# A change to a kernel

A Trainium2 kernel in raw Bass. Each change is traced through the code before it is run; then its result is given, and at the end why.

## The inputs

From the reference program:

~~~python
kernel_name = 'mk_decoder_postln_d2_seqx_r4_c6d460'
~~~

The reference program's inputs, by name, type and shape:

~~~text
x: float32 [4, 512, 512]
ctx_1024: float32 [4, 512, 256]
L0_attn_q_w: float32 [512, 512]
L0_attn_q_b: float32 [512]
L0_attn_k_w: float32 [512, 512]
L0_attn_k_b: float32 [512]
L0_attn_v_w: float32 [512, 512]
L0_attn_v_b: float32 [512]
L0_attn_o_w: float32 [512, 512]
L0_attn_o_b: float32 [512]
L0_xattn_in_proj_w: float32 [512, 256]
L0_xattn_conv_w: float32 [512, 1, 4]
L0_xattn_conv_b: float32 [512]
L0_xattn_x_proj_w: float32 [48, 512]
L0_xattn_dt_proj_w: float32 [512, 16]
L0_xattn_dt_proj_b: float32 [512]
L0_xattn_A_log: float32 [512, 16]
L0_xattn_D: float32 [512]
L0_ffn_w_fc: float32 [1280, 512]
L0_ffn_w_proj: float32 [512, 1280]
L1_attn_weight_qkv: float32 [768, 512]
L1_attn_weight_proj: float32 [512, 512]
L1_xattn_Wq: float32 [512, 2048]
L1_xattn_Wk: float32 [256, 2048]
L1_xattn_Wv: float32 [256, 2048]
L1_xattn_Wo: float32 [2048, 512]
L1_xattn_gq: float32 [128]
L1_xattn_gk: float32 [128]
L1_ffn_lut: float32 [16]
L1_ffn_gate_idx: int32 [1376, 512]
L1_ffn_up_idx: int32 [1376, 512]
L1_ffn_down_idx: int32 [512, 1376]
~~~

## The kernel

This version passes the check below. Parts that the changes do not touch are left out, as marked.

~~~python
from contextlib import ExitStack
import numpy as np
import concourse.bass as bass
from concourse import mybir
F32 = mybir.dt.float32
F32R = mybir.dt.float32r
I32 = mybir.dt.int32
U32 = mybir.dt.uint32
ALU = mybir.AluOpType
ACT = mybir.ActivationFunctionType
AX = mybir.AxisListType
P = 128
B, S, D = 4, 512, 512
KD = D // P
NT = S // P
# ... lines 16 to 23 left out
KVH, QPK = 4, 4
# ... lines 25 to 40 left out
START = 1
STORED0 = 16
def after(c, per, k):
    return c * per + k
# ... lines 45 to 48 left out
        self.nc, self.at = nc, at
    def __call__(self, name, shape, dt=F32):
        t = self.nc.alloc_sbuf_tensor_at(name, shape, dt, offset=self.at)
        size = 4
        for n in shape[1:]:
            size *= n
        self.at += (size + 31) // 32 * 32
        return t
def build(nc, io, stages=5):
    x_in, out = io["x"], io["out"]
    bc_dram = nc.dram_tensor("bc_dram", [B, 2, NST, S], F32).ap()
    w_dram = nc.dram_tensor("w_dram", [NIDX], F32).ap()
    wq_dram = nc.dram_tensor("wq_dram", [XH, P, 2 * KD * P], F32).ap()
    wkv_dram = nc.dram_tensor("wkv_dram", [XH // 4, 2, P, 2 * KC * 4 * XD], F32).ap()
    kept = [nc.dram_tensor(f"x{n}_dram", [B, S, D], F32).ap() for n in range(1, 6)]
    with ExitStack() as ctx:
        sems = []
        def sem(name):
            sems.append(ctx.enter_context(nc.semaphore(name)))
            return sems[-1]
        bank = [ctx.enter_context(nc.psum_tensor(f"bank{i}", [P, 512], F32)) for i in range(8)]
        sb = Space(nc, 16512)
        ident = sb("ident", [P, P])
        ones = sb("ones", [P, P])
        blockmask = sb("blockmask", [P, P])
        hmask = sb("hmask", [P, 4, H0])
        hexp = sb("hexp", [H0, D])
        xc = sb("xc", [P, 2, NT, D])
        xT_at = sb.at
        xT = sb("xT", [P, KD, S])
        xo = sb("xo", [P, NT, D])
# ... lines 80 to 86 stand in the diff
        passed = sem("passed")
        ones_set = sem("ones_set")
        x_loaded = [sem("x_loaded0"), sem("x_loaded1")]
        ln_sum = sem("ln_sum")
        ln_stats = sem("ln_stats")
# ... lines 92 to 97 stand in the diff
        a_done = sem("a_done")
        v_full = sem("v_full")
        stage_loaded = [sem(f"stage_loaded{n}") for n in range(5)]
        down_loaded = [sem(f"down_loaded{n}") for n in range(4)]
        TILES4 = {}
        def list4(*names):
            for name in names:
                TILES4[name] = len(TILES4)
        list4(*[("k", 0, t) for t in range(NT)], *[("v", 0, t) for t in range(NT)], *[("x", k) for k in range(KD)],
              ("q", 0), ("kT", 0))
        for hh in range(XH):
            if hh + 1 < XH:
                list4(("q", hh + 1))
            if hh:
                list4(("o", hh - 1))
            if hh % 4 == 1 and hh // 4 < 3:
                list4(*[("v", hh // 4 + 1, t) for t in range(NT)])
            if hh + 1 < XH:
                list4(("kT", hh + 1))
            list4(*[("pT", hh, k) for k in range(NT)])
            if hh % 4 == 2 and hh // 4 < 3:
                list4(*[("k", hh // 4 + 1, t) for t in range(NT)])
        list4(("o", XH - 1))
        USES = {}
        def list0(*names):
            for name in names:
                USES[name] = len(USES)
        list0(*[("in", 0, n) for n in range(KI)], *[("x", 0, k) for k in range(KD)], ("xdbl", 0),
              *[("dt", 0, n) for n in range(KI)], ("v", 0, 0), ("v", 0, 1), ("v", 0, 2))
        for c in range(B):
            more = c + 1 < B
# ... lines 129 to 177 left out
            for b in range(1, B):
                list3(("at", c, b))
                if c + 1 < B:
                    list3(*[("qkv", c + 1, b - 1, n) for n in range(2)])
            if c + 1 < B:
                list3(*[("qkv", c + 1, B - 1, n) for n in range(2)])
        PER_A = [0, 4 + KF0, 16, len(TILES4), 4 + KF1]
        RING = [2, 4, 4, 3, 4]
        PER_V = [0, 4, 4, 4 * XH + 4, KF1 + 4]
        PER_T = [8, 4, 4, 4, 4]
        A0, V0, T0 = ([sum(per[:n]) * B for n in range(6)] for per in (PER_A, PER_V, PER_T))
        L0 = [16 * n for n in (16, 2, 2, 2, 2)]
        def x_count(n, i):
            return 16 * (n * B // 2 + i + 1)
        def hold(eng):
            eng.sem_inc(passed, 1)
        def ln_first(dve, T, k, free, psum, x, scalar=None):
            dve.wait_ge(ln_out, START + free)
            if scalar is None:
                dve.tensor_tensor(rsum[:, k, :], psum, x, ALU.add).then_inc(ln_sum, 1)
            else:
                dve.scalar_tensor_tensor(rsum[:, k, :], psum, scalar, x, ALU.mult, ALU.add)\
                    .then_inc(ln_sum, 1)
            dve.wait_ge(ln_sum, START + T + 1)
            dve.bn_stats(st6[:, k, 0:6], rsum[:, k, :]).then_inc(ln_stats, 1)
            dve.wait_ge(ln_stats, START + T + 1)
            hold(dve)
            dve.bn_aggr(mv[:, k, :], st6[:, k, 0:6]).then_inc(ln_moments, 1)
        def ln_pool(pool, T, k):
            pool.wait_ge(ln_moments, START + T + 1)
            hold(pool)
# ... lines 209 to 214 stand in the diff
                              ALU.subtract, ALU.mult).then_inc(ln_out, 1)
        s1 = Space(nc, shared_end)
        wq = s1("wq", [P, KD, D]); wk = s1("wk", [P, KD, D])
        wv = s1("wv", [P, KD, D]); wo = s1("wo", [P, KD, D])
        w_in = s1("w_in", [P, KC, DI])
        w_xp = s1("w_xp", [P, KI, DTR + 2 * NST])
        w_dt = s1("w_dt", [DTR, DI])
        qb = s1("qb", [P, KD]); qbn = s1("qbn", [P, KD])
        rows = s1("rows", [6, D], F32R); pick = s1("pick", [6, 3, P], F32R); parts = s1("parts", [6, 4])
        diagD = s1("diagD", [P, KI, P])
        cw = s1("cw", [P, KI, KW]); cb = s1("cb", [P, KI])
        dtb = s1("dtb", [P, KI]); Dc = s1("Dc", [P, KI])
        A = s1("A", [P, KI, NST])
        ctxT = s1("ctxT", [P, KC, S])
        u = s1("u", [P, KI, S]); dt = s1("dt", [P, 2, KI, S]); du = s1("du", [P, KI, S])
        Bb = s1("Bb", [P, 2, 2, S]); Cb = s1("Cb", [P, 2, 2, S])
        h = s1("h", [P, HR, 2, S]); yacc = s1("yacc", [P, KI, S])
        xdbl = s1("xdbl", [DTR + 2 * NST, S])
        qp = s1("qp", [P, KD, S])
        kp = s1("kp", [P, NT, D])
        va = s1("va", [P, NT, 4, P + 2])
        kvb = s1("kvb", [P, 4, P]); ksb = s1("ksb", [P, 4, H0])
        zr = s1("zr", [H0, S]); zT = s1("zT", [P, NT, H0])
        er = s1("er", [P, 2, 2, S])
        x1 = xo
        rows_in = zr
        e_t = yacc
        one_e = kp
        ctx_loaded = sem("ctx_loaded"); w_in_loaded = sem("w_in_loaded"); columns_loaded = sem("columns_loaded")
        dt_loaded = sem("dt_loaded"); wq_loaded = sem("wq_loaded"); wv_loaded = sem("wv_loaded"); wk_loaded = sem("wk_loaded")
        wo0_loaded = sem("wo0_loaded"); rows_loaded = sem("rows_loaded"); ident_loaded = sem("ident_loaded")
# ... lines 246 to 269 left out
        hr = s2("hr", [P, 2, S]); h2 = s2("h2", [P, 2, S])
        x_hi = s2("x_hi", [P, KD, S], F32R); x_lo = s2("x_lo", [P, KD, S], F32R)
        tneg = Space(nc, s2.at)("tneg", [P, KD * F0])
        s2h = Space(nc, shared_end)
        h_hi = s2h("h_hi", [P, KF0, S], F32R); h_lo = s2h("h_lo", [P, KF0, S], F32R)
# ... lines 275 to 285 left out
        at3T = s3("at3T", [P, KD, S])
# ... lines 287 to 297 left out
        oT = s4("oT", [P, XH, S]); woh = s4("woh", [P, 2, D])
# ... lines 299 to 302 left out
        w_hi3 = Space(nc, s4.at)("w_hi3", [P, 2, D], F32R); q4 = s4("q4", [P, 2, S])
        sq = s4("sq", [P, S])
        w_lo3 = Space(nc, s4.at)("w_lo3", [P, 2, D], F32R); kr = s4("kr", [P, 2, S])
        rq = s4("rq", [P, 2, 2, 4]); kss = s4("kss", [P, NT, 4])
        o_hi3 = Space(nc, s4.at)("o_hi3", [P, 2, S], F32R); o_lo3 = Space(nc, s4.at + 2 * 4 * S)("o_lo3", [P, 2, S], F32R)
        p4 = s4("p4", [P, NT, S]); pT = s4("pT", [P, NT, S])
# ... lines 309 to 312 left out
        ctx4 = s4("ctx4", [P, KC, S]); g2 = s4("g2", [P, 4]); lut = s4("lut_sb", [P, LUT])
        ctx_hi = s4("ctx_hi", [P, KC, S], F32R); ctx_lo = s4("ctx_lo", [P, KC, S], F32R)
        x_hi3 = Space(nc, xT_at)("x_hi3", [P, KD, S], F32R); x_lo3 = s4("x_lo3", [P, KD, S], F32R)
# ... lines 316 to 340 left out
        y_hi = Space(nc, xT_at)("y_hi", [P, KD, S], F32R); y_lo = s5("y_lo", [P, KD, S], F32R)
        w_rounded = sem("w_rounded"); gate_split = sem("gate_split"); up_split = sem("up_split"); y_split = sem("y_split")
        sg = s5("sg", [P, 2, S]); h5 = s5("h5", [P, 2, S])
        h5_hi = s5("h5_hi", [P, HR5, S], F32R); h5_lo = s5("h5_lo", [P, HR5, S], F32R)
# ... lines 345 to 363 left out
        def _(sp):
            def load_chunk(n, c, p, view):
                if n in (1, 4):
                    sp.wait_ge(stored, STORED0 + 16 * (n - 1) * B + 16 * (c + 1))
                sp.wait_ge(ln_sum, START + T0[n] + after(c, PER_T[n], -PER_T[n]))
                sp.dma_start(xc[:, p, :, :], view(kept[n - 1], c)).then_inc(x_loaded[p], 16)
            def weights(n, dst, src):
                sp.dma_start(dst[:], src.rearrange("(k p) n -> p k n", p=P)).then_inc(stage_loaded[n], 16)
# ... lines 372 to 374 left out
            def load_w(dst, name, loaded):
                sp.dma_start(dst[:], io[name].rearrange("(k p) n -> p k n", p=P)).then_inc(loaded, 16)
# ... lines 377 to 382 left out
            for dst, name in ((qb, "q_b"), (cb, "conv_b"), (dtb, "dt_b"), (Dc, "D")):
                sp.dma_start(dst[:], io[name]).then_inc(columns_loaded, 16)
# ... lines 385 to 393 left out
            for dst, name in ((blockmask, "c_block"), (hmask, "c_hmask")):
                sp.dma_start(dst[:], io[name]).then_inc(consts_in, 16)
            load_w(wq, "wq", wq_loaded)
            load_w(wo, "wo", wo0_loaded)
            for c in range(B):
# ... lines 399 to 406 left out
                hold(sp)
# ... lines 408 to 422 left out
            if stages >= 3:
                sp.wait_ge(stored, STORED0 + 32 * B)
                for c in range(B):
                    load_chunk(2, c, c % 2, places_of)
            if stages >= 4:
# ... lines 428 to 487 left out
                for c in range(B):
                    for p in (c % 2,):
                        sp.wait_ge(stored, STORED0 + 48 * B)
# ... lines 491 to 534 left out
            sp.wait_ge(stored, STORED0 + 16 * B * stages)
        @block.tensor
        def _(pe):
            def group(dst, pairs, inc=None):
                for k, (l, r) in enumerate(pairs):
                    m = pe.matmul(dst, l, r, start=(k == 0), stop=(k == len(pairs) - 1))
# ... lines 541 to 555 left out
            def use(*name):
                k = USES[name]
                for last, n in USES.items():
                    if n == k - 2:
                        pe.wait_ge(*FREED[last])
# ... lines 561 to 595 left out
            def keys_values(c, n, gs):
# ... lines 597 to 600 left out
                for a, g in enumerate(gs):
                    dst = d[:, a * (P + 2):(a + 1) * (P + 2)]
                    group(dst, [(kp[:, t, g * P:(g + 1) * P], va[:, t, g, :]) for t in range(NT)], bank_full if g in (2, 3) else None)
# ... lines 604 to 655 left out
            pe.wait_ge(stored, STORED0)
# ... lines 657 to 793 left out
            if stages >= 4:
# ... lines 795 to 801 left out
                for c in range(B):
                    for i, p in ((c // 2, c % 2),):
# ... lines 804 to 807 left out
                        def three4(dst, pairs, inc):
                            for n, (l, r) in enumerate(pairs):
                                m = pe.matmul(dst, l, r, start=(n == 0), stop=(n == len(pairs) - 1))
# ... lines 811 to 929 left out
            if stages >= 5:
                def three(c, dst, w_hi, w_lo, f0, fw, inc):
                    for k in range(KD):
                        pe.wait_ge(a_done, START + A0[4] + after(c, PER_A[4], k + 1))
                        pe.matmul(dst, w_hi[:, k, f0:f0 + fw], y_hi[:, k, :], start=(k == 0), stop=False)
                        pe.matmul(dst, w_lo[:, k, f0:f0 + fw], y_hi[:, k, :], start=False, stop=False)
                    for k in range(KD):
                        pe.wait_ge(y_split, START + after(c, KD, k + 1))
                        m = pe.matmul(dst, w_hi[:, k, f0:f0 + fw], y_lo[:, k, :], start=False, stop=(k == KD - 1))
# ... lines 939 to 976 left out
        def _(act):
# ... lines 978 to 980 left out
            def bring(dst, src, **more):
                act.activation(dst, src, ACT.Copy, **more).then_inc(a_done, 1)
# ... lines 983 to 992 left out
            def exp_relu(j, name, bias, minus):
                d, free = full(*name)
                act.wait_ge(qk_ready, START + max(0, j - 1))
                act.activation(er[:, j % 2, 0, :], d[:, :], ACT.Relu, scale=-1.0, bias=minus).then_inc(neg_ready, 1)
                act.activation(er[:, j % 2, 1, :], d[:, :], ACT.Relu, bias=bias).then_inc(free, 1)
                act.wait_ge(neg_ready, START + j + 1)
                act.activation(er[:, j % 2, 0, :], er[:, j % 2, 0, :], ACT.Exp, scale=-1.0).then_inc(e_ready, 1)
            def query(c, n):
                exp_relu(8 * c + 4 + n, ("q", c, n), qb[:, n:n + 1], qbn[:, n:n + 1])
            def key(c, t):
                exp_relu(8 * c + t, ("k", c, t), 0.0, 0.0)
            def value(c, t):
                d, free = full("v", c, t)
                act.activation(va[:, t, :, 0:P], d[:, :].rearrange("p (g e) -> p g e", g=4), ACT.Copy).then_inc(free, 1)
            def gate_u(c):
                for et in range(KI):
                    act.wait_ge(*FREED["in", c, et])
                    act.activation(u[:, et, :], u[:, et, :], ACT.Silu, bias=cb[:, et:et + 1]).then_inc(u_ready, 1)
            def copy_xdbl(c):
                d, free = full("xdbl", c)
                act.wait_ge(xdbl_stored, START + 16 * c)
                act.activation(xdbl[:, :], d[0:DTR + 2 * NST, :], ACT.Copy).then_inc(free, 1)
                act.wait_ge(*FREED["xdbl", c])
                act.sem_inc(xdbl_copied, 1)
                act.dma_start(bc_dram[bass.ds(c, 1), :, :, :].rearrange("a e n s -> (a e n) s"),
                              xdbl[DTR:DTR + 2 * NST, :]).then_inc(xdbl_stored, 16)
            def relu_abs(c, et):
                d, free = full("dt", c, et)
                act.activation(dt[:, c % 2, et, :], d[:, :], ACT.Relu, bias=dtb[:, et:et + 1])
                act.activation(e_t[:, et, :], d[:, :], ACT.Abs, bias=dtb[:, et:et + 1]).then_inc(free, 1)
            def exp_pair(c, m):
                act.wait_ge(*FREED["dt", c, 2 * m])
                act.wait_ge(*FREED["dt", c, 2 * m + 1])
                act.activation(e_t[:, 2 * m:2 * m + 2, :], e_t[:, 2 * m:2 * m + 2, :], ACT.Exp, scale=-1.0).then_inc(sp_e, 1)
            def plus_one(c, m):
                act.wait_ge(sp_e, START + after(c, 2, m + 1))
                act.activation(one_e[:, 2 * m:2 * m + 2, :], e_t[:, 2 * m:2 * m + 2, :], ACT.Identity, bias=1.0).then_inc(sp_p, 1)
# ... lines 1030 to 1035 stand in the diff
                    act.wait_ge(dt_ready, START + after(c + 1, 2, 2))
                for m in range(2):
                    act.activation(yacc[:, 2 * m:2 * m + 2, :], x1[:, 2 * m:2 * m + 2, :], ACT.Silu).then_inc(silu_ready, 1)
            for k in range(KD):
                turned(0, k)
            gate_u(0)
            act.wait_ge(rows_loaded, START + 48)
            act.activation(rows[:, :], rows_in[0:6, :], ACT.Copy).then_inc(rows_hi, 1)
            copy_xdbl(0)
            for et in range(KI):
                relu_abs(0, et)
            for m in range(2):
                exp_pair(0, m)
            for m in range(2):
                plus_one(0, m)
            logs(0)
            value(0, 0)
            value(0, 1)
            for c in range(B):
                more = c + 1 < B
                for U in range(NU):
                    w, et = unit_of(U)
                    if w == 0:
                        act.wait_ge(dt_ready, START + after(c, 2, et // 2 + 1))
                    for n in range(2):
                        G = 2 * (c * NU + U) + n
                        act.wait_ge(scanned, START + max(0, G - 1))
                        act.activation(bank[2 + n][:, :], dt[:, c % 2, et, :], ACT.Exp,
                                       scale=A[:, et, 2 * w + n:2 * w + n + 1]).then_inc(dA_ready, 1)
                        if n == 0:
                            if U == 0:
                                value(c, 2)
                            if U == 1:
                                value(c, 3)
                            if U == 16 and more:
                                turned(c + 1, 0)
                            if U == 18 and more:
                                turned(c + 1, 1)
                            if U == 20:
                                d, free = full("zt", c)
                                act.activation(zr[:, :], d[0:H0, :], ACT.Copy).then_inc(free, 1)
                                if more:
                                    turned(c + 1, 3)
                            if U in (20, 21) and more:
                                relu_abs(c + 1, 2 * U - 40)
                            if U in (22, 23):
                                act.wait_ge(qk_ready, START + after(c, 8, 8))
                                for g in (2 * U - 44, 2 * U - 43):
                                    d, free = full("spread", c, g)
                                    act.activation(er[:, g // 2, g % 2, :], d[:, :], ACT.Copy).then_inc(free, 1)
# ... lines 1086 to 1091 stand in the diff
                                key(c, U - 4)
                            if U == 8:
                                key(c, 3)
                            if U in (10, 12, 14):
                                query(c, (U - 10) // 2)
                            if U == 15:
                                query(c, 3)
                            if U == 13 and more:
                                gate_u(c + 1)
                            if U == 18 and more:
                                copy_xdbl(c + 1)
                                turned(c + 1, 2)
                            if U in (20, 21) and more:
                                relu_abs(c + 1, 2 * U - 39)
                            if U in (22, 23) and more:
                                exp_pair(c + 1, U - 22)
                            if U == 24 and more:
                                plus_one(c + 1, 1)
                            if U == 26 and more:
                                logs(c + 1)
                            if U == 31:
                                if more:
                                    value(c + 1, 0)
                                    value(c + 1, 1)
                                gate_x1(c)
            if stages >= 2:
                act.wait_ge(y_added, START + after(B, NU, 0))
                act.wait_ge(fc_loaded, START + 16)
                act.activation(wabs[:, :], w1[:, :, :].rearrange("p k n -> p (k n)"), ACT.Abs, accum_out=am[:, 0, 0:1])\
                    .then_inc(abs_sum, 1)
                act.wait_ge(abs_sum, START + 1)
# ... lines 1123 to 1131 left out
                for c in range(B):
                    for p in (c % 2,):
# ... lines 1134 to 1136 left out
                        for f in range(KF0):
                            d = filled(1, c, 4 + f)
                            act.wait_ge(h2_ready, START + after(c, KF0, max(0, f - 1)))
                            act.activation(hr[:, f % 2, :], d[:, :], ACT.Relu, scale=am[:, 1, 0:1]).then_inc(a_done, 1)
# ... lines 1141 to 1145 left out
            if stages >= 3:
                act.wait_ge(a_full, START + A0[2])
                for dst, name in ((wqkv, "wqkv"), (wpr, "wpr")):
                    act.dma_start(dst[:], io[name].rearrange("(k p) n -> p k n", p=P)).then_inc(stage_loaded[2], 16)
# ... lines 1150 to 1163 left out
                def exps(c, b):
                    s = sce[:, b * H0:(b + 1) * H0, 0:b + 1]
                    act.wait_ge(sm_sub, START + after(c, B, b + 1))
                    act.activation(s, s, ACT.Exp, scale=float(HD) ** -0.5).then_inc(sm_exp, 1)
# ... lines 1168 to 1197 left out
            if stages >= 4:
                act.wait_ge(stage_loaded[3], START + L0[3])
                for c in range(B):
                    for p in (c % 2,):
# ... lines 1202 to 1216 left out
                        def turned_keys(hh):
                            act.wait_ge(g2_ready, START + 1)
                            bring(kr[:, hh % 2, :], got("kT", hh), scale=g2[:, 2:3])
                        def exps(hh):
                            for t in range(NT):
                                act.wait_ge(nmax_ready, START + after(c, 4 * XH, 4 * hh + t + 1))
                                act.activation(p4[:, t, :], bank[4 + t][:, :], ACT.Exp, bias=sm4[:, 4 + t:5 + t],
                                               scale=rq[:, hh % 2, 1, t:t + 1], accum_out=sm4[:, 8 + t:9 + t]).then_inc(p_exp, 1)
# ... lines 1225 to 1336 left out
        def _(dve):
            def norms(n, c, psum_of, x_of, dst_of, k0, v0, scalar=None, between=()):
# ... lines 1339 to 1341 left out
                def last(t):
                    ln_last(dve, T0[n] + after(c, PER_T[n], k0 + t), t % 2, dst_of(t))
# ... lines 1344 to 1346 left out
                for t in range(1, NT):
                    first(t)
                    last(t - 1)
                last(NT - 1)
# ... lines 1351 to 1354 left out
            dve.tensor_scalar(A[:, :, :], A[:, :, :], -1.0, None, ALU.mult).then_inc(A_neg, 1)
            dve.tensor_scalar(qbn[:, :], qb[:, :], -1.0, None, ALU.mult).then_inc(A_neg, 1)
# ... lines 1357 to 1359 left out
            def conv(c, et):
                d, free = full("in", c, et)
                dve.wait_ge(du_ready, START + after(c, KI, 0))
                dve.tensor_scalar(u[:, et, :], d[:, :], cw[:, et, KW - 1:KW], None, ALU.mult).then_inc(conv_step, 1)
                for j in range(KW - 2, -1, -1):
                    late = KW - 1 - j
                    dve.wait_ge(conv_step, START + after(c, 3 * KI, 3 * et + late))
                    dve.scalar_tensor_tensor(u[:, et, late:], d[:, 0:S - late], cw[:, et, j:j + 1], u[:, et, late:],
                                             ALU.mult, ALU.add).then_inc(conv_step if j else free, 1)
            def elu(j, dst):
                dve.wait_ge(e_ready, START + j + 1)
                dve.tensor_tensor(dst, er[:, j % 2, 0, :], er[:, j % 2, 1, :], ALU.add).then_inc(qk_ready, 1)
# ... lines 1372 to 1388 left out
                    dve.tensor_tensor(dt[:, c % 2, two, :], dt[:, c % 2, two, :], e_t[:, two, :], ALU.add).then_inc(dt_ready, 1)
            def unit(c, U):
                w, et = unit_of(U)
                G, W = c * NU + U, c * NW + w
                s = G % HR
                dve.wait_ge(dBu_ready, START + G + 1)
                for n in range(2):
                    dve.wait_ge(dA_ready, START + 2 * G + n + 1)
                    dve.tensor_tensor_scan(h[:, s, n, :], bank[2 + n][:, :], h[:, s, n, :], 0.0,
                                           ALU.mult, ALU.add).then_inc(scanned, 1)
                if et == 0:
                    dve.wait_ge(c_loaded[w % 2], START + 16 * (W // 2 + 1))
                dve.wait_ge(scanned, START + 2 * G + 2)
                dve.tensor_tensor(h[:, s, :, :], h[:, s, :, :], Cb[:, w % 2, :, :], ALU.mult).then_inc(hC_ready, 1)
            def key_value(c, g):
                d, free = full("kv", c, g // 3)
                a = g % 3 * (P + 2)
                dve.tensor_tensor(kvb[:, g, :], d[:, a:a + P], blockmask[:, :], ALU.mult).then_inc(kv_masked, 1)
                m = dve.tensor_tensor(ksb[:, g, :], hmask[:, g, :], d[:, a + P:a + P + 1].to_broadcast([P, H0]), ALU.mult)
                if g >= 2:
                    m.then_inc(free, 1)
            def normalise(c):
                d, free = full("z", c)
                zf = zT[:, :, :].rearrange("p t n -> p (t n)")
                dve.tensor_scalar(zf, d[:, 0:NT * H0], 1e-6, None, ALU.add).then_inc(free, 1)
                dve.wait_ge(*FREED["z", c])
                dve.reciprocal(zf, zf).then_inc(z_ready, 1)
            def attended(c, g):
                d, free = full("at", c, g)
                dve.wait_ge(*FREED["spread", c, g])
                dve.tensor_tensor(er[:, g // 2, g % 2, :], d[:, :], er[:, g // 2, g % 2, :], ALU.mult).then_inc(free, 1)
# ... lines 1420 to 1428 stand in the diff
                    dve.wait_ge(silu_ready, START + after(c, 2, et // 2 + 1))
                    dve.tensor_tensor(yacc[:, et, :], bank[4 + et][:, :], yacc[:, et, :], ALU.mult).then_inc(y_gated, 1)
            def first_gated(c, t):
                d, _ = full("yt", c, t)
                ln_first(dve, after(c, 8, 4 + t), t % 2, after(c, 8, 4 + max(0, t - 1)), d[:, :], x1[:, t, :])
            def last_gated(c, t):
                ln_last(dve, after(c, 8, 4 + t), t % 2, xo[:, t, :])
            for et in range(KI):
                conv(0, et)
            dve.wait_ge(ident_loaded, START + 16)
            dve.tensor_reduce(parts[:, 0:1], ident[0:6, 1:6:2], AX.X, ALU.add).then_inc(parts_set, 1)
            dve.tensor_reduce(parts[:, 1:4], ident[0:6, 0:6].rearrange("p (j e) -> p j e", e=2), AX.X, ALU.add).then_inc(parts_set, 1)
            dve.wait_ge(parts_set, START + 2)
            dve.tensor_scalar(parts[:, 0:1], parts[:, 0:1], -1.0, None, ALU.mult).then_inc(parts_set, 1)
            for j in range(3):
                dve.tensor_scalar(pick[:, j, :], ones[0:6, :], parts[:, 1 + j:2 + j], None, ALU.mult)
            for et in range(KI):
                dve.tensor_scalar(diagD[:, et, :], ident[:, :], Dc[:, et:et + 1], None, ALU.mult).then_inc(D_ready, 1)
            dve.wait_ge(parts_set, START + 3)
            dve.wait_ge(rows_hi, START + 1)
            dve.scalar_tensor_tensor(rows[:, :], rows[:, :], parts[:, 0:1], rows_in[0:6, :], ALU.mult, ALU.add).then_inc(rows_ready, 1)
            dve.wait_ge(consts_in, START + 32)
            for m in range(2):
                minus_rest(0, m)
            logs_rest(0)
            add_relu(0)
            for c in range(B):
                more = c + 1 < B
                for U in range(NU):
                    unit(c, U)
                    if U == 0 and c:
                        gated(c - 1)
# ... lines 1461 to 1475 stand in the diff
                        key(c, U - 4)
                    if U == 8:
                        key(c, 3)
                    if U in (5, 7, 9, 11) and more:
                        conv(c + 1, (U - 5) // 2)
                    if U in (10, 12, 14):
                        query(c, (U - 10) // 2)
                    if U == 15:
                        query(c, 3)
                    if U == 15:
                        for g in range(3):
                            key_value(c, g)
                    if U == 16:
                        key_value(c, 3)
                    if U == 18:
                        normalise(c)
                    if U in (23, 24):
                        attended(c, 2 * U - 46)
                        attended(c, 2 * U - 45)
                    if U == 24 and more:
                        minus_rest(c + 1, 0)
                        minus_rest(c + 1, 1)
                    if U == 27 and more:
                        logs_rest(c + 1)
                    if U == 28 and more:
# ... lines 1501 to 1508 stand in the diff
                first_gated(B - 1, t)
                last_gated(B - 1, t - 1)
            last_gated(B - 1, NT - 1)
            if stages >= 2:
                def x_rest(c):
                    for k in range(KD):
                        dve.wait_ge(a_done, START + A0[1] + after(c, PER_A[1], k + 1))
                        dve.tensor_tensor(x_lo[:, k, :], bank[k][:, :], x_hi[:, k, :], ALU.subtract).then_inc(x_split, 1)
                dve.wait_ge(abs_all, START + 1)
                dve.tensor_scalar(am[:, 1, 0:2], bank[6][:, 0:2], 1.0 / (D * F0), 1e-5, ALU.mult, ALU.max).then_inc(thr_set, 1)
                dve.wait_ge(thr_set, START + 1)
                dve.tensor_scalar(am[:, 1, 2:4], am[:, 1, 0:2], 0.7, None, ALU.mult).then_inc(thr_set, 1)
                dve.wait_ge(thr_set, START + 2)
                dve.tensor_scalar(am[:, 0, 2:4], am[:, 1, 2:4], -1.0, None, ALU.mult).then_inc(thr_set, 1)
                dve.wait_ge(thr_set, START + 3)
                for n, w, q in ((0, w1, q1), (1, w2, q2)):
                    wf = w[:, :, :].rearrange("p k n -> p (k n)")
                    dve.wait_ge(abs_sum, START + 2)
                    dve.wait_ge(tern, START + n)
                    dve.tensor_scalar(tneg[:, :], wf, am[:, 0, 2 + n:3 + n], None, ALU.is_lt).then_inc(tern_n, 1)
                    dve.wait_ge(tern_n, START + n + 1)
                    if n == 0:
                        x_rest(0)
                    dve.scalar_tensor_tensor(q[:, :, :].rearrange("p k n -> p (k n)"), wf, am[:, 1, 2 + n:3 + n], tneg[:, :],
                                             ALU.is_gt, ALU.subtract).then_inc(tern, 1)
                for c in range(B):
                    for p in (c % 2,):
                        def rest(f):
                            dve.wait_ge(h_rounded, START + after(c, KF0, f + 1))
                            dve.tensor_tensor(h_lo[:, f, :], h2[:, f % 2, :], h_hi[:, f, :], ALU.subtract).then_inc(h_ready, 1)
                        for f in range(KF0):
                            dve.wait_ge(a_done, START + A0[1] + after(c, PER_A[1], 4 + f + 1))
                            dve.wait_ge(h_ready, START + after(c, KF0, max(0, f - 1)))
                            dve.tensor_tensor(h2[:, f % 2, :], hr[:, f % 2, :], hr[:, f % 2, :], ALU.mult).then_inc(h2_ready, 1)
# ... lines 1543 to 1547 left out
                        dve.wait_ge(stored, STORED0 + 16 * B + 16 * c)
                        norms(1, c, lambda t: bank[4 + t][:, :], lambda t: xc[:, p, t, :], lambda t: xo[:, t, :], 0, 0,
                              scalar=am[:, 1, 1:2])
            if stages >= 3:
                dve.wait_ge(stage_loaded[2], START + L0[2])
                for c in range(B):
                    for p in (c % 2,):
# ... lines 1555 to 1571 left out
                        def attend(c, b):
# ... lines 1573 to 1578 left out
                            dve.tensor_tensor(s, s, r.rearrange("p (n a) -> p n a", a=1).to_broadcast([P, H0, b + 1]),
                                              ALU.mult).then_inc(p3_ready, 1)
# ... lines 1581 to 1583 left out
                            dst = at3[:, b, :].rearrange("p (g r d) -> p g r d", g=KVH, r=QPK)
                            dve.tensor_tensor(dst, weight(b, 0), part(c, 0, (QPK + 1) * HD, 1).to_broadcast([P, KVH, QPK, HD]), ALU.mult)\
                                .then_inc(at_first, 1)
                            dve.wait_ge(at_first, START + after(c, B, b + 1))
                            for a in range(1, b + 1):
# ... lines 1589 to 1591 left out
                                dve.tensor_tensor(dst, dst, pv[:, n % 2, :, :, :], ALU.add).then_inc(at_added, 1)
# ... lines 1593 to 1596 left out
                        def last(t):
                            ln_last(dve, T0[2] + after(c, PER_T[2], t), t % 2, xo[:, t, :])
# ... lines 1599 to 1608 left out
                        dve.wait_ge(stored, STORED0 + 32 * B + 16 * c)
                        last(0)
# ... lines 1611 to 1615 left out
                        last(1)
# ... lines 1617 to 1621 left out
                        last(2)
# ... lines 1623 to 1625 left out
                        last(3)
            if stages >= 4:
                dve.wait_ge(stage_loaded[3], START + L0[3])
                dve.tensor_tensor(g2[:, 2:3], g2[:, 0:1], g2[:, 1:2], ALU.mult).then_inc(g2_ready, 1)
# ... lines 1630 to 1634 left out
                def look_up(c, hh):
# ... lines 1636 to 1647 left out
                    for b in range(1, 4):
                        dve.wait_ge(lut_step, START + n0 + done)
                        hold(dve)
# ... lines 1651 to 1665 left out
                for c in range(B):
                    for p in (c % 2,):
                        def key_norms(g):
                            for t in range(NT):
# ... lines 1670 to 1672 left out
                                dve.wait_ge(ln_out, START + T0[3] + after(c, 4, 0))
                                dve.tensor_tensor(rsum[:, t % 2, :], kt4[:, t, :], kt4[:, t, :], ALU.mult).then_inc(k_square, 1)
                                dve.wait_ge(k_square, START + after(c, 16, n + 1))
                                dve.tensor_reduce(kss[:, t, :], rsum[:, t % 2, :].rearrange("p (n d) -> p n d", d=XD), AX.X, ALU.add)\
                                    .then_inc(k_sum, 1)
                            dve.wait_ge(k_sum, START + after(c, 16, 4 * g + 4))
                            dve.tensor_scalar(kss[:, :, :], kss[:, :, :], 1.0 / XD, LN_EPS, ALU.mult, ALU.add).then_inc(k_mean, 1)
                        def key_scale(g):
                            dve.wait_ge(k_pow, START + after(c, 4, g + 1))
                            for t in range(NT):
                                v = kt4[:, t, :].rearrange("p (n d) -> p n d", d=XD)
                                dve.tensor_tensor(v, v, kss[:, t, :].rearrange("p (n a) -> p n a", a=1).to_broadcast([P, 4, XD]),
                                                  ALU.mult).then_inc(k_scaled, 1)
                        def query_mean(hh):
                            dve.wait_ge(rq_full, START + after(c, XH, hh + 1))
                            dve.wait_ge(p_exp, START + after(c, 4 * XH, max(0, 4 * hh - 4)))
                            dve.tensor_scalar(rq[:, hh % 2, 0, :], bank[3][:, 0:4], 1.0 / XD, LN_EPS, ALU.mult, ALU.add).then_inc(rq_raw, 1)
# ... lines 1690 to 1719 left out
                        for hh in range(XH):
                            for t in range(NT):
# ... lines 1722 to 1727 left out
                                dve.scalar_tensor_tensor(sm4[:, 4 + t:5 + t], sm4[:, t:t + 1], -1.0, rq[:, hh % 2, 1, t:t + 1],
                                                         ALU.mult, ALU.mult).then_inc(nmax_ready, 1)
                            for t in range(NT):
# ... lines 1731 to 1734 left out
                                dve.tensor_scalar(p4[:, t, :], p4[:, t, :], sm4[:, 12 + t:13 + t], None, ALU.mult).then_inc(p_ready, 1)
# ... lines 1736 to 1757 left out
                        dve.wait_ge(stored, STORED0 + 48 * B + 16 * c)
                        norms(3, c, lambda t: bank[4 + t][:, :], lambda t: xc[:, p, t, :], lambda t: xo[:, t, :], 0, 4 * XH)
            if stages >= 5:
                for c in range(B):
                    for p in (c % 2,):
                        for f, f0, fw in tiles(F1):
                            dve.wait_ge(a_done, START + A0[4] + after(c, PER_A[4], 4 + f + 1))
                            dve.wait_ge(v_full, START + V0[4] + after(c, PER_V[4], f + 1))
                            dve.tensor_tensor(h5[0:fw, f % 2, :], bank[2 + f % 2][0:fw, :], sg[0:fw, f % 2, :], ALU.mult).then_inc(h5_ready, 1)
# ... lines 1767 to 1775 left out
                        dve.wait_ge(stored, STORED0 + 64 * B + 16 * c)
                        norms(4, c, lambda t: bank[4 + t][:, :], lambda t: xc[:, p, t, :], lambda t: xo[:, t, :], 0, KF1)
        @block.gpsimd
        def _(pool):
            def store_chunk(n, c):
                view = places_of if n == 2 else rows_of
                pool.wait_ge(ln_out, START + T0[n] + after(c, PER_T[n], PER_T[n]))
                pool.dma_start(view(kept[n] if n + 1 < stages else out, c), xo[:, :, :]).then_inc(stored, 16)
            for one in sems:
                if one is not stored:
                    pool.sem_inc(one, START)
            pool.dma_start(hexp[:, :], io["c_hexp"]).then_inc(stored, 16)
            pool.wait_ge(ones_set, START + 1)
            def inputs(c, et):
                pool.wait_ge(dt_ready, START + after(c, 2, et // 2 + 1))
                pool.wait_ge(u_ready, START + after(c, KI, KI))
                if c:
                    pool.wait_ge(dBu_ready, START + c * NU - KI + et + 1)
                pool.tensor_tensor(du[:, et, :], dt[:, c % 2, et, :], u[:, et, :], ALU.mult).then_inc(du_ready, 1)
            def input_of(c, U):
                w, et = unit_of(U)
                G, W = c * NU + U, c * NW + w
                if et == 0:
                    pool.wait_ge(b_loaded[w % 2], START + 16 * (W // 2 + 1))
                if w == 0:
                    pool.wait_ge(du_ready, START + after(c, KI, et + 1))
                pool.wait_ge(y_added, START + max(0, G - HR + 1))
                pool.wait_ge(hC_ready, START + max(0, G - 2))
                pool.tensor_tensor(h[:, G % HR, :, :], du[:, et:et + 1, :].to_broadcast([P, 2, S]),
                                   Bb[:, w % 2, :, :], ALU.mult).then_inc(dBu_ready, 1)
            for et in range(KI):
                inputs(0, et)
# ... lines 1808 to 1826 stand in the diff
                for a in range(b + 1):
                    m = pairs_to(b) + a
                    if a == 0:
                        pool.wait_ge(a_done, START + A0[2] + TILES3["qkv", c, b, 1] + 1)
                    pool.wait_ge(sc_ready, START + after(c, PAIRS, max(0, m - 1)))
                    pool.tensor_tensor(prod[:, m % 2, :, :, :], part(c, b, 0, QPK),
                                       part(c, a, QPK * HD, 1).to_broadcast([P, KVH, QPK, HD]), ALU.mult).then_inc(pr_ready, 1)
            def values_of(c, b):
                for a in range(1, b + 1):
                    m = adds_to(b) + a - 1
                    pool.wait_ge(p3_ready, START + after(c, B, b + 1))
                    pool.wait_ge(at_added, START + after(c, ADDS, max(0, m - 1)))
                    pool.tensor_tensor(pv[:, m % 2, :, :, :], weight(b, a),
                                       part(c, a, (QPK + 1) * HD, 1).to_broadcast([P, KVH, QPK, HD]), ALU.mult).then_inc(pv_ready, 1)
            def attention(c):
                if c == 0:
                    scores_of(0, 0)
                    scores_of(0, 1)
                    scores_of(0, 2)
                    values_of(0, 1)
                values_of(c, 2)
                scores_of(c, 3)
                ln_pool(pool, T0[2] + after(c, PER_T[2], 0), 0)
                values_of(c, 3)
                if c + 1 < B:
                    scores_of(c + 1, 0)
                ln_pool(pool, T0[2] + after(c, PER_T[2], 1), 1)
                if c + 1 < B:
                    scores_of(c + 1, 1)
                ln_pool(pool, T0[2] + after(c, PER_T[2], 2), 0)
                if c + 1 < B:
                    values_of(c + 1, 1)
                    scores_of(c + 1, 2)
                ln_pool(pool, T0[2] + after(c, PER_T[2], 3), 1)
                store_chunk(2, c)
            def cross(c):
# ... lines 1863 to 1867 left out
                for hh in range(XH):
# ... lines 1869 to 1872 left out
                    hold(pool)
                    pool.tensor_scalar(r[:, 1, :], r[:, 0, :], float(XD) ** -0.5, None, ALU.mult).then_inc(rq_pow, 1)
                    if hh % 4 == 3 and hh < XH - 1:
                        key_rms(hh // 4 + 1)
                for t in range(NT):
                    ln_pool(pool, T0[3] + after(c, PER_T[3], t), t % 2)
                store_chunk(3, c)
            for n in range(1, min(stages, 5)):
# ... lines 1881 to 1888 left out
                with pool.Fori(0, B // 2) as i:
                    for p in range(2):
                        c = 2 * i + p
                        for t in range(NT):
                            ln_pool(pool, T0[n] + after(c, PER_T[n], t), t % 2)
                        store_chunk(n, c)
def kernel(**inp):
# ... lines 1896 to 1907 left out
    host = {k: arr(v).T for k, v in turned.items()} | {k: arr(v) for k, v in plain.items()}
    for k in ("q_b", "conv_b", "dt_b", "D"):
        host[k] = host[k].reshape(KD, P).T
# ... lines 1911 to 1914 left out
    host["idx"] = np.concatenate([arr(f"L1_ffn_{n}_idx").T.reshape(-1) for n in ("gate", "up", "down")]).reshape(UNITS, P, UL)
# ... lines 1916 to 1923 left out
    io["out"] = nc.dram_tensor("out_x", [B, S, D], F32, kind="ExternalOutput").ap()
# ... lines 1925 to 1927 left out
~~~

## The check

Each version is built for the chip and then run in the instruction-level simulator with its race detector on. The run must end, and the outputs must be finite and agree with the reference within bounds. A version can fail by a data race, a semaphore race, a deadlock, NaN or inf, wrong values, a read of memory that it has not written, or a refusal by the build. The simulator fills memory that was never written with NaN and refuses most reads of bytes that still belong to an earlier tile.

## Change 1, to the kernel above

~~~diff
--- before.py
+++ after.py
@@ -80,7 +80,7 @@
         rsum = sb("rsum", [P, 2, D])
         st6 = sb("st6", [P, 2, 8])
         mv = sb("mv", [P, 2, 2])
-        rstd = sb("rstd", [P, 2, 2])
+        rstd = sb("rstd", [P, 2, 4])
         mhalf = sb("mhalf", [P, 16])
         shared_end = sb.at
         consts_in = sem("consts_in")
@@ -92,6 +92,7 @@
         ln_moments = sem("ln_moments")
         ln_eps = sem("ln_eps")
         ln_rstd = sem("ln_rstd")
+        ln_shift = sem("ln_shift")
         ln_out = sem("ln_out")
         stored = sem("stored")
         a_full = sem("a_full")
@@ -209,6 +210,14 @@
             pool.tensor_scalar(rstd[:, k, 1:2], mv[:, k, 1:2], LN_EPS, None, ALU.add).then_inc(ln_eps, 1)
             pool.wait_ge(ln_eps, START + T + 1)
             pool.tensor_tensor(rstd[:, k, 0:1], rstd[:, k, 1:2], mhalf[:, 0:1], ALU.pow).then_inc(ln_rstd, 1)
+        def ln_pool_shift(pool, T, k, S):
+            ln_pool(pool, T, k)
+            pool.wait_ge(ln_rstd, START + T + 1)
+            hold(pool)
+            pool.tensor_scalar(rstd[:, k, 2:3], mv[:, k, 0:1], rstd[:, k, 0:1], -1.0, ALU.mult, ALU.mult).then_inc(ln_shift, 1)
+        def ln_last_act(act, S, k, dst):
+            act.wait_ge(ln_shift, START + S + 1)
+            act.activation(dst, rsum[:, k, :], ACT.Identity, scale=rstd[:, k, 0:1], bias=rstd[:, k, 2:3]).then_inc(ln_out, 1)
         def ln_last(dve, T, k, dst):
             dve.wait_ge(ln_rstd, START + T + 1)
             dve.tensor_scalar(dst, rsum[:, k, :], mv[:, k, 0:1], rstd[:, k, 0:1],
@@ -1030,6 +1039,11 @@
             def logs(c):
                 act.wait_ge(sp_s, START + after(c, 2, 2))
                 act.activation(one_e[:, :, :], one_e[:, :, :], ACT.Ln).then_inc(sp_l, 1)
+            def last(c, t):
+                act.wait_ge(stored, STORED0 + 16 * c)
+                ln_last_act(act, 8 * c + t, t % 2, x1[:, t, :])
+            def last_gated(c, t):
+                ln_last_act(act, 8 * c + 4 + t, t % 2, xo[:, t, :])
             def gate_x1(c):
                 act.wait_ge(ln_out, START + after(c, 8, 4))
                 if c + 1 < B:
@@ -1086,6 +1100,14 @@
                             if U == 24 and more:
                                 plus_one(c + 1, 0)
                         else:
+                            if U == 3 and c:
+                                last_gated(c - 1, 0)
+                                last_gated(c - 1, 1)
+                            if U == 5 and c:
+                                last_gated(c - 1, 2)
+                                last_gated(c - 1, 3)
+                            if U in range(28, 32):
+                                last(c, U - 28)
                             if U == 3:
                                 key(c, 0)
                             if U in (5, 6):
@@ -1420,9 +1442,6 @@
             def first(c, t):
                 d, _ = full("out", c, t)
                 ln_first(dve, after(c, 8, t), t % 2, after(c, 8, max(0, t - 1)), d[:, :], xc[:, c % 2, t, :])
-            def last(c, t):
-                dve.wait_ge(stored, STORED0 + 16 * c)
-                ln_last(dve, after(c, 8, t), t % 2, x1[:, t, :])
             def gated(c):
                 for et in range(KI):
                     dve.wait_ge(y_added, START + after(c, NU, NU - KI + et + 1))
@@ -1461,15 +1480,9 @@
                     if U == 1 and c:
                         first_gated(c - 1, 0)
                         first_gated(c - 1, 1)
-                    if U == 2 and c:
-                        last_gated(c - 1, 0)
-                        last_gated(c - 1, 1)
                     if U == 3 and c:
                         first_gated(c - 1, 2)
                         first_gated(c - 1, 3)
-                    if U == 4 and c:
-                        last_gated(c - 1, 2)
-                        last_gated(c - 1, 3)
                     if U == 3:
                         key(c, 0)
                     if U in (5, 6):
@@ -1501,8 +1514,6 @@
                         add_relu(c + 1)
                     if U in range(26, 30):
                         first(c, U - 26)
-                    if U in range(27, 31):
-                        last(c, U - 27)
             gated(B - 1)
             first_gated(B - 1, 0)
             for t in range(1, NT):
@@ -1808,19 +1819,20 @@
             for c in range(B):
                 for U in range(NU):
                     if U in (29, 30, 31):
-                        ln_pool(pool, after(c, 8, U - 29), (U - 29) % 2)
+                        ln_pool_shift(pool, after(c, 8, U - 29), (U - 29) % 2, 8 * c + U - 29)
                     if U == 0 and c:
-                        ln_pool(pool, after(c - 1, 8, 3), 1)
+                        ln_pool_shift(pool, after(c - 1, 8, 3), 1, 8 * (c - 1) + 3)
                     if U in (4, 6) and c:
-                        ln_pool(pool, after(c - 1, 8, U), 0)
-                        ln_pool(pool, after(c - 1, 8, U + 1), 1)
+                        ln_pool_shift(pool, after(c - 1, 8, U), 0, 8 * (c - 1) + U)
+                        ln_pool_shift(pool, after(c - 1, 8, U + 1), 1, 8 * (c - 1) + U + 1)
                     if U == 8 and c:
                         store_chunk(0, c - 1)
                     input_of(c, U)
                 if c + 1 < B:
                     for et in range(KI):
                         inputs(c + 1, et)
-            for t in range(3, 8):
+            ln_pool_shift(pool, after(B - 1, 8, 3), 1, 8 * (B - 1) + 3)
+            for t in range(4, 8):
                 ln_pool(pool, after(B - 1, 8, t), t % 2)
             store_chunk(0, B - 1)
             def scores_of(c, b):
~~~

### Trace

1. Hunks in order.
 - `rstd` becomes `[P, 2, 4]`.
 - New semaphore `ln_shift`.
 - New `ln_pool_shift` (Pool writes `rstd[:, k, 2:3]`) and `ln_last_act` (ACT reads `rsum`, `rstd` and increments `ln_out`).
 - ACT gains `last` (writes x1, which is xo) and `last_gated`.
 - ACT calls these in the n=1 branch: U=3 and 5 for chunk c-1, U=28..31 for chunk c.
 - DVE loses `last`, its `stored` wait, and the calls at U=2, 4 and 27..30.
 - Pool calls `ln_pool_shift` for every T of stage 0 except the last chunk's t=4..7.

2. Space and initial value. `Space` rounds to 32 bytes: 2*2*4 = 16 rounds to 32, and 2*4*4 = 32 stays 32. Nothing moves. `ln_shift` is made by `sem(...)`, so it is in `sems`, and `for one in sems: ... pool.sem_inc(one, START)` gives it 1.

3. Operands. Pool's `tensor_scalar` takes a [P,1] SBUF input, a [P,1] pointer scalar and the immediate -1.0; no PSUM is involved. It gives mean*rstd*-1. ACT computes rsum*rstd - mean*rstd, the same normalisation; the Trainium skill's ScalarE page gives func(scale*in+bias) with scale and bias as per-partition pointers. `ACT.Identity` is already used in `plus_one`. Both scalars are F32. The values agree up to rounding.

4. Who writes the bytes read? The shift reads `rstd[:, k, 0:1]` after `pool.wait_ge(ln_rstd, START + T + 1)`, which matches the increment for that T. `mv` is covered by the `ln_moments` wait inside `ln_pool`. ACT waits on `ln_shift`, which follows `ln_rstd`, `ln_moments`, `ln_stats` and `ln_sum`, so rsum and both scalars are complete.

5. Does S match the count? For c=0, t=0..2 give S=0,1,2 at U=29,30,31, and t=3 gives S=3 at c=1, U=0. U=4 gives S=4,5 and U=6 gives 6,7. For c=1, S runs 8..15 likewise. With B=4 the tail gives S=27 and no more. ACT's last wait is `last(3,3)`: START+28, met by exactly the 28th increment. T equals S throughout, because A0/T0 for stage 0 is 0.

6. Reuse of slot k. The next writer of `rsum[:, k]` is `ln_first` for T+2. `first(c,2)` waits on `ln_out` START+8c+1, which is `last(c,0)` on ACT; `first(c,3)` waits on 8c+2. `first_gated` t=0 and 1 wait on 8c+4, t=2 on 8c+5, t=3 on 8c+6. Slots 0 and 1 are therefore read before being overwritten. `bn_aggr` into `mv` and Pool's writes to `rstd` for T+2 come after that wait, hence after the older shift and the ACT read.

7. Mixed incrementers of `ln_out`: ACT until T=27, DVE from T=28. Can a DVE increment stand in for an ACT one? DVE's `last_gated(B-1, 0)` follows `first_gated(B-1, 0)`, whose `ln_first` waits for START+28, which needs all of ACT's increments. After that only DVE increments in this stage. Within ACT the calls run in T order: U=28..31, then 3 and 5 of the next chunk. The skill's ScalarE queue is strict FIFO, and both increments come from the same engine. Every threshold is met by one fixed sequence.

8. x1/xo. `last` on ACT waits on `stored` at STORED0+16c, so the store of chunk c-1 (Pool, U=8) has left xo. DVE loses that wait, but reaches xo only after `first_gated`, which waits for `ln_out` 8c+4 and so follows ACT's `stored` wait. `gate_x1` waits on `ln_out` 8c+4 before reading x1. `last_gated` overwrites xo[t] only after `ln_shift` for 4+t, which follows DVE's read of x1[t]. `gate_x1`'s reads precede `silu_ready`, on which DVE's `gated` depends before its `yt` result. `store_chunk` waits on 8c+8.

9. Deadlock at U=28..31. ACT at U=28 has already issued both dA activations, then waits for S=0. Pool produces it at U=29 before `input_of(29)`, after `input_of(28)`, which needs `hC_ready` 26 (units 0..25). DVE gave moments 0 at U=26. DVE at U=28 runs unit 28 with the dA already issued, then `first(c,2)` waits for `last(c,0)`: open.
 ACT U=29 needs `scanned` up to unit 28, and unit 28 precedes that `first`. `last(c,1)` needs Pool U=30 and moments from DVE U=27. DVE `first(c,3)` at U=29 then gets 8c+2. ACT U=30 needs S=2: Pool U=31, moments from DVE U=28. No cycle.

10. ACT U=31 waits for S=3, made at Pool's next-chunk U=0, after `input_of(31)` and all of `inputs(c+1, ...)`. Those need `hC_ready` 29, `dt_ready` for c+1 (`add_relu` at DVE U=28, fed by ACT `logs` at U=26) and `u_ready` (ACT U=13). None is behind ACT U=31. `value(c+1, 0)` now sits after `last(c,3)`; does Pool need it first? Pool needs `y_added` 31-HR+1 from PE. HR and PE's order are left out, but before the change DVE at U=30 already waited for this same Pool point ahead of unit 31, and ACT's dA for n=1 at U=31 is issued before the wait. No printed line makes Pool depend on `value(c+1, 0)`. In the last chunk the post-loop `ln_pool_shift` supplies S=27.

11. Gated part. DVE U=1 runs `first_gated` 0 and 1. ACT U=3 waits for S=4,5 from Pool U=4, after `input_of(3)`, which needs `hC_ready` for one unit of the chunk. DVE U=3 waits for 8c'+5 and 8c'+6 from ACT U=3, whose dA for unit 3 is already issued. Would ACT's later `key(c, 0)` hold back a needed `yt`? ACT U=3 needs only yt 0 and 1, consumed at DVE U=1 before unit 2's scan, on which ACT already waited. ACT U=5 needs S=6,7 from Pool U=6; their moments come from DVE U=3, before unit 4, whose scan ACT U=5 already waited for. Pool's `store_chunk` at U=8 needs 8c'+8 from ACT U=5. This closes.

12. Names. DVE keeps its own `last_gated` for the last chunk; `norms` defines its own `last`, so removing the outer DVE one leaves no printed caller. ACT's `exps`-style helpers do not collide in printed lines. The parameter `S` shadows only locally.

13. Weighing. The riskiest new access is ACT's read of `rsum`/`rstd` against DVE's next `ln_first` on the same slot; `dve.wait_ge(ln_out, START + free)` closes it. The riskiest wait is `last(c,3)` at ACT U=31, closed by Pool's path needing nothing behind it in printed lines. Left-out PE order is the remaining doubt. A pass is forecast.

Verdict before the run: it passes the check (chance of passing: 87 in 100).

### Result

The version passed the check. It also gave the right result on a Trainium2 chip.

## Why change 1 passed

A near version deadlocked:

~~~text
DeadlockException: Deadlock detected!
simulate(): machine quiescent with 10 timeline(s) still parked — deadlock:
  The program has branches, so an instruction said to be still to come may never run.
  Core 0: ACT is stuck at I-13161 (Activation, kernel.py:220): ln_shift (Sem110) is 28 and must be >= 29. Everything found on this core that adds to it has run; PL I-25070 (TensorScalarPtr, kernel.py:217) is the last in program order.
  Core 0: SP is stuck at I-353 (DMACopy, kernel.py:378): ln_sum (Sem105) is 29 and must be >= 33. DVE I-17656 (TensorTensor, kernel.py:198) would add 1, but comes 8 instructions after I-17644, where DVE is stuck; 67 more instructions would add to it.
[cut]
~~~

From that version to this one:

~~~diff
--- before.py
+++ after.py
@@ -1832,5 +1832,6 @@
                     for et in range(KI):
                         inputs(c + 1, et)
-            for t in range(3, 8):
+            ln_pool_shift(pool, after(B - 1, 8, 3), 1, 8 * (B - 1) + 3)
+            for t in range(4, 8):
                 ln_pool(pool, after(B - 1, 8, t), t % 2)
             store_chunk(0, B - 1)
~~~

The change could most easily have broken at the last tile (t=3) of chunk 3's first layer norm. ACT's `last(c, U - 28)` runs at U=31 in every chunk, so `last(3, 3)` waits for `START + 27 + 1` = 29 on `ln_shift`. In chunks 0 to 2 that increment comes from Pool's next-chunk `if U == 0 and c:` call. Chunk 3 has no next chunk, so only the tail can supply it: `ln_pool_shift(pool, after(B - 1, 8, 3), 1, 8 * (B - 1) + 3)`.

The near version left t=3 in `for t in range(3, 8)` with plain `ln_pool`, which never touches `ln_shift`. Its increments were T=0..26, that is 27, and 27 + START = 28. The message says exactly this: ACT stuck, "ln_shift (Sem110) is 28 and must be >= 29", everything that adds to it has run. SP's `ln_sum` stall at 29 (28 additions) follows, since DVE stalls too; DVE's own wait is not named, and is likely one fed by ACT work behind `last(3, 3)`.

In the passing version t=4..7 of chunk 3 stay on `ln_pool`, rightly, because DVE's `last_gated(B - 1, ...)` normalises them from `mv` and `rstd` without the shift.

The deciding rule comes from the code and the message: a wait's threshold must be reached by increments the program contains.

The trace in hindsight. Step 5 decided it: it counted S up to 27 and tied ACT's last wait to "exactly the 28th increment", the very increment the near version lacked; step 10 named its source, "the post-loop `ln_pool_shift` supplies S=27". The thresholds recount correctly: 8c+1 and 8c+2 for `first`, 8c+4 to 8c+6 for `first_gated`, `hC_ready` 26 and 29. Step 10 rested on left-out lines for HR and PE's order; the simulator pass settles that open doubt about a cycle there, and the run on the chip also gave the right result.

To carry over. When the last step of a pipelined loop moves to another engine behind a new semaphore, count that semaphore's increments through the epilogue as well, and compare the total with the consumer's final threshold.
